# A change to a kernel

A Trainium2 kernel in raw Bass. Each change is traced through the code before it is run; then its result is given, and at the end why.

## The inputs

The reference program's inputs, by name, type and shape:

~~~text
x: float32 [4, 128, 128, 128]
L0_conv_A_kernel: float32 [128, 7, 7]
L0_conv_B_kernel: float32 [128, 7, 7]
L0_conv_gate_A_kernel: float32 [128, 7, 7]
L0_conv_gate_B_kernel: float32 [128, 7, 7]
L0_conv_W_out: float32 [128, 128]
L0_conv_b_out: float32 [128]
L1_conv_wf0: float32 [128, 128]
L1_conv_uf0: float32 [128, 128]
L1_conv_bf0: float32 [128]
L1_conv_wf1: float32 [128, 128]
L1_conv_uf1: float32 [128, 128]
L1_conv_bf1: float32 [128]
L1_conv_wi: float32 [128, 128]
L1_conv_ui: float32 [128, 128]
L1_conv_bi: float32 [128]
L1_conv_wo: float32 [128, 128]
L1_conv_uo: float32 [128, 128]
L1_conv_bo: float32 [128]
L1_conv_wc: float32 [128, 128]
L1_conv_uc: float32 [128, 128]
L1_conv_bc: float32 [128]
~~~

## The kernel

This version passes the check below. Parts that the changes do not touch are left out, as marked.

~~~python
from contextlib import ExitStack
import numpy as np
import concourse.bass as bass
from concourse import mybir
F32 = mybir.dt.float32
F16 = mybir.dt.float16
BF16 = mybir.dt.bfloat16
I32 = mybir.dt.int32
ALU = mybir.AluOpType
ACT = mybir.ActivationFunctionType
P = 128
B, HW, C = 4, 128, 128
T = 8
NT = HW // T
TILES = NT * NT
PH = T * T
K = 7
HALO = K // 2
UP, TP = NT + 2, NT + 1
PLANE = UP * TP
XP = NT * TP + NT
XROW = XP + 1
GC = 4
G = C // GC
GN_EPS = 1e-5
SCAN_EPS = 1e-6
STEPS = 8
PLAIN = 1.0 - 0.5 ** STEPS
SROWS = HW + T - 1
DIAGS = 2 * HW - 1
GATES = ("f0", "f1", "i", "o", "c")
NSIG = 4
NG = len(GATES)
W_EXP = 13
EXPONENT = 0x7F800000
TINY = 2.0 ** -100
CORNER = 2 * K - 1
SLOTS = 4
CONV_RING = 3
STAT_AHEAD = 2
TAPS_A_GROUP = 3
TAP_GROUPS = range(1, 2 + K * K // TAPS_A_GROUP)
W_MAX_GROUP = 19
def hold(engine, sem, value, held):
    engine.wait_ge(sem, value)
    engine.sem_inc(held, 1)
def kept_buffers(nc, ctx):
    def sb(name, shape, dtype=F32):
        return ctx.enter_context(nc.sbuf_tensor(name, shape, dtype))
    return {
        "kernels": sb("kernels", [P, 2, K * K]),
        "tap_sum": sb("tap_sum", [P, 1]),
        "corner_conv": sb("corner_conv", [P, K, K * B]),
        "bias": sb("gate_bias", [P, NG]),
        "ps_scale": sb("ps_scale", [P, 1]),
        "w_split": sb("gate_w_split", [P, 2, 2, NG, P], F16),
        "w_bias": sb("gate_w_bias", [P, NSIG * P], BF16),
        "eye": sb("eye", [P, P]),
    }
def stage1(nc, keep, x_tiles, toeplitz, corner_x, corner_kernels, identity, lstm_w, lstm_b, lstm_b_row, conv_out, stats_out):
    with ExitStack() as ctx:
        def sb(name, shape):
            return ctx.enter_context(nc.sbuf_tensor(name, shape, F32))
        def sem(name):
            return ctx.enter_context(nc.semaphore(name))
        x_in = [sb(f"x_in{s}", [P, GC, B, XROW]) for s in range(SLOTS)]
        toep = [sb(f"toep{s}", [P, GC, 2, P]) for s in range(SLOTS)]
        gate = [sb(f"gate{s}", [P, B * TILES]) for s in range(2)]
        prod = [sb(f"prod{s}", [P, 2, B * TILES]) for s in range(2)]
        soft = [sb(f"soft{s}", [P, 2 * B * TILES]) for s in range(2)]
        all_ones = sb("all_ones", [P, P])
        bn = sb("bn", [P, B, 6])
        mv = sb("mv", [P, B, 2])
        dev = sb("dev", [P, B])
        ssq = sb("ssq", [P, B])
        var_eps = [sb(f"var_eps{s}", [P, B]) for s in range(2)]
        minus_half = sb("minus_half", [P, B])
        shift_scale = [sb(f"shift_scale{s}", [P, 2, B]) for s in range(SLOTS)]
        corner = sb("corner", [P, CORNER, CORNER * B])
        w = sb("gate_w", [P, 2 * NG * P])
        w_abs = sb("gate_w_abs", [P, 2 * NG * P])
        w_max = sb("w_max", [P, 4])
        eye = keep["eye"]
        max_diag = sb("max_diag", [P, P])
        w_scale = sb("w_scale", [P, 1])
        bias_row = sb("gate_bias_row", [P, NSIG * P])
        bias_rest = sb("gate_bias_rest", [P, 2, NSIG * P])
        bias_bf = ctx.enter_context(nc.sbuf_tensor("gate_bias_bf", [P, 3, NSIG * P], BF16))
        conv_ps = [ctx.enter_context(nc.psum_tensor(f"conv_ps{r}", [P, B * TILES], F32)) for r in range(CONV_RING)]
        mean_ps = ctx.enter_context(nc.psum_tensor("mean_ps", [P, 512], F32))
        ssq_ps = ctx.enter_context(nc.psum_tensor("ssq_ps", [P, 512], F32))
# ... lines 92 to 116 left out
        w_loaded = sem("w_loaded")
        prepared = sem("prepared")
        w_part_max = sem("w_part_max")
        w_all_max = sem("w_all_max")
# ... lines 121 to 123 left out
        def _(sp):
            def load(g):
                s = g % SLOTS
                sp.dma_start(x_in[s][:].rearrange("p c b t -> p (c b t)"), x_tiles[g]).then_inc(x_loaded[s], 16)
                sp.dma_start(toep[s][:].rearrange("k c r m -> k (c r m)"), toeplitz[g]).then_inc(toep_loaded[s], 16)
            def store(g):
                s = g % SLOTS
                sp.wait_ge(rstd_ready, g + 1)
                sp.dma_start(stats_out[g:g + 1], shift_scale[s][0:1].rearrange("p k b -> p k b")
                             ).then_inc(stats_stored[s], 16)
                sp.wait_ge(soft_done, g + 1)
                sp.dma_start(conv_out[g * 2:g * 2 + 2].rearrange("q p t -> p q t"),
                             soft[g % 2][:].rearrange("p (q t) -> p q t", q=2)).then_inc(conv_stored[g % 2], 16)
            for g in range(2):
                load(g)
            sp.dma_start(corner[:], corner_x).then_inc(corner_loaded, 16)
            sp.dma_start(keep["kernels"][:], corner_kernels).then_inc(corner_loaded, 16)
            for g in range(2, SLOTS):
                load(g)
            sp.dma_start(w[:], lstm_w).then_inc(w_loaded, 16)
            sp.dma_start(keep["bias"][:], lstm_b).then_inc(w_loaded, 16)
            sp.dma_start(eye[:], identity).then_inc(w_loaded, 16)
            sp.dma_start(bias_row[:], lstm_b_row.partition_broadcast(P)).then_inc(w_loaded, 16)
# ... lines 147 to 175 left out
        def _(pe):
            def sum_of_means(g):
                pe.wait_ge(part_mean, g + 1)
                pe.matmul(mean_ps[:, 0:B], all_ones[:], mv[:, :, 0], start=True, stop=True).then_inc(sum_mean, 1)
            def sum_of_squares(g):
                pe.wait_ge(part_ssq, g + 1)
                pe.matmul(ssq_ps[:, 0:B], all_ones[:], ssq[:], start=True, stop=True).then_inc(sum_ssq, 1)
            def channel(g, c):
                m = g * GC + c
                if m >= CONV_RING:
                    pe.wait_ge(prod_done, m - CONV_RING + 1)
                for bb in range(0, B, 2):
                    for right in range(2):
                        rhs = tiles_of(x_in[g % SLOTS], c, bb, right)
                        mm = pe.matmul(conv_ps[m % CONV_RING][:, bb * TILES:(bb + 2) * TILES],
                                       toep[g % SLOTS][:, c, right, :], rhs, start=(right == 0), stop=(right == 1))
                mm.then_inc(conv_done, 1)
            def spread_weight_max():
                pe.wait_ge(w_part_max, 1)
                pe.matmul(wmax_ps, all_ones[:], max_diag[:], start=True, stop=True).then_inc(w_all_max, 1)
            pe.wait_ge(ones_set, 1)
            for g in range(STAT_AHEAD):
# ... lines 198 to 216 left out
            def sigmoid(g, c):
                m = g * GC + c
                main = slice(c % 2 * PH, c % 2 * PH + PH)
                other = slice(PH - c % 2 * PH, P - c % 2 * PH)
                act.wait_ge(conv_done, m + 1)
                act.activation(gate[c // 2][main], conv_ps[m % CONV_RING][other], ACT.Sigmoid).then_inc(gate_done, 1)
            def exp_log(g):
                act.preload_act_table_set("natural_log_exp_and_others")
                act.wait_ge(abs_done, g + 1)
                act.activation(soft[g % 2][:], soft[g % 2][:], ACT.Exp, scale=-1.0).then_inc(exp_done, 1)
                act.wait_ge(exp_done, g + 1)
                act.activation(soft[g % 2][:], soft[g % 2][:], ACT.Ln, bias=1.0).then_inc(log_done, 1)
# ... lines 229 to 239 left out
        def _(dve):
            def part_means(g):
                s = g % SLOTS
                dve.wait_ge(x_loaded[s], 16 * (g // SLOTS + 1))
                for b in range(B):
                    half = x_in[s][:, :, b, 0:NT * TP].rearrange("p c (u t) -> p c u t", t=TP)
                    op = dve.bn_stats(bn[:, b, :], half[:, :, 0:NT:2, 0:NT])
                op.then_inc(bn_done, 1)
                dve.wait_ge(bn_done, g + 1)
                for b in range(B):
                    op = dve.bn_aggr(mv[:, b, :], bn[:, b, :])
                op.then_inc(part_mean, 1)
            def part_squares(g):
                s = g % SLOTS
                dve.wait_ge(sum_mean, g + 1)
                if g >= SLOTS:
                    dve.wait_ge(normed, g - SLOTS + 1)
                    dve.wait_ge(stats_stored[s], 16 * (g // SLOTS))
                dve.tensor_scalar(shift_scale[s][:, 0, :], mean_ps[:, 0:B], -1.0 / P, None, ALU.mult
                                  ).then_inc(dev_step, 1)
                dve.wait_ge(dev_step, 3 * g + 1)
                dve.tensor_tensor(dev[:], mv[:, :, 0], shift_scale[s][:, 0, :], ALU.add).then_inc(dev_step, 1)
                dve.wait_ge(dev_step, 3 * g + 2)
                dve.tensor_tensor(dev[:], dev[:], dev[:], ALU.mult).then_inc(dev_step, 1)
                dve.wait_ge(dev_step, 3 * g + 3)
                dve.tensor_tensor(ssq[:], dev[:], mv[:, :, 1], ALU.add).then_inc(part_ssq, 1)
            def variance(g):
                dve.wait_ge(sum_ssq, g + 1)
                if g >= 2:
                    dve.wait_ge(rstd_ready, g - 1)
                dve.tensor_scalar(var_eps[g % 2][:], ssq_ps[:, 0:B], 1.0 / P, GN_EPS, ALU.mult, ALU.add
                                  ).then_inc(var_ready, 1)
            def multiply(g, c):
                m = g * GC + c
                main = slice(c % 2 * PH, c % 2 * PH + PH)
                dve.wait_ge(gate_done, m + 1)
                if c == 0 and g >= 2:
                    dve.wait_ge(soft_done, g - 1)
                dve.tensor_tensor(prod[g % 2][main, c // 2], conv_ps[m % CONV_RING][main], gate[c // 2][main], ALU.mult
                                  ).then_inc(prod_done, 1)
            def flat(g):
                return prod[g % 2][:].rearrange("p q t -> p (q t)")
            def absolute(g):
                dve.wait_ge(prod_done, GC * (g + 1))
                if g >= 2:
                    dve.wait_ge(conv_stored[g % 2], 16 * (g // 2))
                dve.tensor_scalar(soft[g % 2][:].bitcast(I32), flat(g).bitcast(I32), 0x7FFFFFFF, None,
                                  ALU.bitwise_and).then_inc(abs_done, 1)
            def softplus(g):
                dve.wait_ge(log_done, g + 1)
                dve.scalar_tensor_tensor(out=soft[g % 2][:], in0=flat(g), scalar=0.0, in1=soft[g % 2][:],
                                         op0=ALU.max, op1=ALU.add).then_inc(soft_done, 1)
            chained = [0]
            def chain(op):
                chained[0] += 1
                op.then_inc(prepared, 1)
                dve.wait_ge(prepared, chained[0])
            def corner_taps(turn):
                acc = keep["corner_conv"]
                if turn == 0:
                    dve.wait_ge(corner_loaded, 32)
                    dve.tensor_reduce(keep["tap_sum"][:], keep["kernels"][:, 1, :], mybir.AxisListType.X, ALU.add)
                for k in range(turn * TAPS_A_GROUP, min((turn + 1) * TAPS_A_GROUP, K * K)):
                    p, q = divmod(k, K)
                    src = corner[:, K - 1 - p:2 * K - 1 - p, (K - 1 - q) * B:(2 * K - 1 - q) * B]
                    tap = keep["kernels"][:, 1, k:k + 1]
                    if k == 0:
                        chain(dve.tensor_scalar(acc[:], src, tap, None, ALU.mult))
                    else:
                        chain(dve.scalar_tensor_tensor(out=acc[:], in0=src, scalar=tap, in1=acc[:],
                                                       op0=ALU.mult, op1=ALU.add))
            def largest_weights():
                dve.wait_ge(w_loaded, 64)
                chain(dve.tensor_scalar(w_abs[:].bitcast(I32), w[:].bitcast(I32), 0x7FFFFFFF, None, ALU.bitwise_and))
                chain(dve.tensor_reduce(w_max[:, 0:1], w_abs[:], mybir.AxisListType.X, ALU.max))
                dve.tensor_scalar(max_diag[:], eye[:], w_max[:, 0:1], None, ALU.mult).then_inc(w_part_max, 1)
                dve.memset(keep["w_bias"][:], 0.0)
            def weight_scale():
                dve.wait_ge(w_all_max, 1)
                op = dve.tensor_reduce(w_max[:, 1:2], wmax_ps, mybir.AxisListType.X, ALU.max)
                op.then_inc(w_max_read, 1)
                dve.wait_ge(w_max_read, 1)
                chain(dve.tensor_scalar(w_max[:, 2:3], w_max[:, 1:2], TINY, None, ALU.max))
                chain(dve.tensor_scalar(w_max[:, 3:4].bitcast(I32), w_max[:, 2:3].bitcast(I32), EXPONENT, None,
                                        ALU.bitwise_and))
                chain(dve.reciprocal(w_max[:, 2:3], w_max[:, 3:4]))
                chain(dve.tensor_scalar(w_scale[:], w_max[:, 2:3], 2.0 ** W_EXP, None, ALU.mult))
                chain(dve.tensor_scalar(keep["ps_scale"][:], w_max[:, 3:4], 2.0 ** -W_EXP, None, ALU.mult))
            def split_weights():
                chain(dve.tensor_scalar(w[:], w[:], w_scale[:, 0:1], None, ALU.mult))
                hi, lo = (keep["w_split"][:, q].rearrange("p a g m -> p (a g m)") for q in range(2))
                chain(dve.tensor_copy(hi, w[:]))
                chain(dve.tensor_tensor(lo, w[:], hi, ALU.subtract))
            def split_bias():
                chain(dve.tensor_scalar(bias_row[:], bias_row[:], w_scale[:, 0:1], None, ALU.mult))
                chain(dve.tensor_copy(bias_bf[:, 0], bias_row[:]))
                chain(dve.tensor_tensor(bias_rest[:, 0], bias_row[:], bias_bf[:, 0], ALU.subtract))
                chain(dve.tensor_copy(bias_bf[:, 1], bias_rest[:, 0]))
                chain(dve.tensor_tensor(bias_rest[:, 1], bias_rest[:, 0], bias_bf[:, 1], ALU.subtract))
                chain(dve.tensor_copy(bias_bf[:, 2], bias_rest[:, 1]))
                for q in range(3):
                    row = slice(32 * q, 32 * q + 1)
                    op = dve.tensor_copy(keep["w_bias"][row, :], bias_bf[row, q])
                chain(op)
            def extra(g):
                if g in TAP_GROUPS:
                    corner_taps(TAP_GROUPS.index(g))
                elif g == W_MAX_GROUP:
                    largest_weights()
                elif g == W_MAX_GROUP + 4:
                    weight_scale()
                elif g == W_MAX_GROUP + 5:
                    split_weights()
                elif g == W_MAX_GROUP + 6:
                    split_bias()
            dve.memset(all_ones[:], 1.0).then_inc(ones_set, 1)
# ... lines 356 to 375 left out
def tiles_of(x, c, b, right):
    rows = x[:, c, b:b + 2, right * TP:(right + NT) * TP].rearrange("p b (u t) -> p b u t", t=TP)
    return rows[:, :, :, 0:NT]
CHUNK = T // 2
CHUNKS = 2 * T
RING = 4
BANKS = 4
UNITS = CHUNKS * CHUNK // 2
S_LEN = (T - 1) * 2 * HW + T - 1 + HW * HW
def corner_phases(chunk):
    i, half = divmod(chunk, 2)
    if i <= HALO:
        th, row = 0, i + HALO
    elif i >= T - HALO:
        th, row = NT - 1, i - (T - HALO)
    else:
        return None
    if half == 0:
        return th, row, 0, HALO, HALO + 1, 0
    return th, row, 1, 0, HALO, NT - 1
def stage2(nc, keep, ln, conv, stats, x_res, w_out, b_out, group_mean, out, x2_last):
    with ExitStack() as ctx:
        def sb(name, shape):
            return ctx.enter_context(nc.sbuf_tensor(name, shape, F32))
        def sem(name):
            return ctx.enter_context(nc.semaphore(name))
# ... lines 402 to 421 left out
        ps = [ctx.enter_context(nc.psum_tensor(f"y_ps{s}", [P, 2 * TILES], F32)) for s in range(BANKS)]
        small_ps = ctx.enter_context(nc.psum_tensor("small_ps", [P, 512], F32))
# ... lines 424 to 452 left out
        IMAGES = 2
        def by_row(pair):
            return pair.rearrange("p j (u t) -> p u j t", t=NT)
        def patches_before(chunk):
            return sum(corner_phases(c) is not None for c in range(chunk))
        PATCHES = patches_before(CHUNKS)
        def target(b, chunk, half):
            i, j = chunk // 2, chunk % 2 * CHUNK + 2 * half
            start = (i + j) * HW + i
            rows = skewed[b % IMAGES][:, start:start + HW * HW].rearrange("p (u r t i) -> p u r t i", r=T, t=NT, i=T)
            return rows[:, :, 0:2, :, 0]
# ... lines 464 to 481 left out
        def _(pe):
            pe.wait_ge(weights_ready, 1)
            pe.matmul(small_ps[:, 0:1], w_plain[:], eps_col[:], start=True, stop=True).then_inc(bias_ps, 1)
            for n in range(B * CHUNKS):
                b, chunk = divmod(n, CHUNKS)
# ... lines 487 to 502 left out
            pe.wait_ge(stat_step, 1)
            pe.matmul(small_ps[:, 4:4 + B], avg[:], mv[:, :, 0], start=True, stop=True).then_inc(stat_ps, 1)
            pe.wait_ge(stat_step, 5)
            pe.matmul(small_ps[:, 8:8 + B], avg[:], dev[:], start=True, stop=True).then_inc(stat_ps, 1)
        @block.gpsimd
        def _(pool):
            pool.memset(minus_half[:], -0.5)
            pool.wait_ge(factor_ready, 1)
            for n in range(B * CHUNKS):
# ... lines 512 to 520 left out
                fac = factor[:, row, col:col + count, b]
                pool.tensor_scalar(cell, cell, SCAN_EPS, None, ALU.add).then_inc(patch, 1)
                pool.wait_ge(patch, k + 1)
                pool.tensor_tensor(cell, cell, fac, ALU.mult).then_inc(patch, 1)
                hold(pool, patch, k + 2, held)
                pool.tensor_scalar(cell, cell, SCAN_EPS, None, ALU.subtract).then_inc(patched, 1)
            pool.wait_ge(var_ready, 1)
            pool.tensor_tensor(ln[:, 1, :], var_eps[:], minus_half[:], ALU.pow).then_inc(ln_ready, 1)
            pool.wait_ge(ln_ready, 1)
            pool.tensor_tensor(ln[:, 0, :], ln[:, 0, :], ln[:, 1, :], ALU.mult).then_inc(ln_ready, 1)
            pool.wait_ge(ln_ready, 2)
        @block.scalar
# ... lines 533 to 568 left out
        def _(dve):
            steps = [0]
            def chain(op):
                steps[0] += 1
                op.then_inc(prep, 1)
                dve.wait_ge(prep, steps[0])
            dve.memset(eps_col[:], SCAN_EPS)
            dve.wait_ge(small_loaded, 48)
            dve.tensor_scalar(w_plain[:], w_raw[:], PLAIN, None, ALU.mult).then_inc(weights_ready, 1)
            dve.wait_ge(gn_loaded, 32)
            chain(dve.tensor_scalar(shift[:], gn[:, 0, :], keep["tap_sum"][:, 0:1], None, ALU.mult))
            by_b = acc[:].rearrange("p i (j b) -> p (i j) b", b=B)
            for b in range(B):
                op = dve.tensor_scalar(by_b[:, :, b], by_b[:, :, b], shift[:, b:b + 1], gn[:, 1, b:b + 1],
                                       ALU.add, ALU.mult)
            op.then_inc(corner_gate, 1)
            dve.wait_ge(corner_sig, 1)
            kern = keep["kernels"][:, 0, :].unsqueeze(2).broadcast_to([P, K * K, B])
            flat = acc[:].rearrange("p i (j b) -> p (i j) b", b=B)
            dve.tensor_tensor(flat, zed[:].rearrange("p (k b) -> p k b", b=B), kern, ALU.mult).then_inc(corner_a, 1)
            dve.wait_ge(corner_sig, 2)
            fac = factor[:].rearrange("p i j b -> p (i j b)")
            chain(dve.tensor_scalar(zed[:], zed[:], 1.0 / PLAIN, None, ALU.mult))
            chain(dve.scalar_tensor_tensor(out=fac, in0=cc[:], scalar=1.0, in1=zed[:], op0=ALU.add, op1=ALU.mult))
            chain(dve.tensor_tensor(cc[:], cc[:], cc[:], ALU.mult))
            chain(dve.tensor_tensor(cc4[:], cc[:], cc[:], ALU.mult))
            chain(dve.scalar_tensor_tensor(out=fac, in0=cc[:], scalar=1.0, in1=fac, op0=ALU.add, op1=ALU.mult))
            dve.scalar_tensor_tensor(out=fac, in0=cc4[:], scalar=1.0, in1=fac, op0=ALU.add, op1=ALU.mult
                                     ).then_inc(factor_ready, 1)
            dve.wait_ge(bias_ps, 1)
            dve.tensor_tensor(bias[:], small_ps[:, 0:1], b_col[:], ALU.add).then_inc(bias_ready, 1)
            dve.wait_ge(bias_ready, 1)
            def bank_stats(b, chunk, half):
                return dve.bn_stats(bn[:, b, 2 * chunk + half, :], target(b, chunk, half))
            def aggregate(b):
                dve.wait_ge(image_stats, b + 1)
                dve.bn_aggr(mv[:, b, :], bn[:, b].rearrange("p n s -> p (n s)")).then_inc(image_aggr, 1)
            for n in range(B * CHUNKS):
                b, chunk = divmod(n, CHUNKS)
                s = n % RING
                if chunk == 0 and b >= IMAGES:
                    dve.wait_ge(stored[b % IMAGES], 16 * 4 * (b // IMAGES))
                dve.wait_ge(x_loaded[s], 16 * (n // RING + 1))
                dve.wait_ge(y_done, n + 1)
                dve.scalar_tensor_tensor(
                    out=target(b, chunk, 0).rearrange("p u j t -> p u (j t)"),
                    in0=ps[2 * n % BANKS][:].rearrange("p (u m) -> p u m", u=NT), scalar=bias[:, 0:1],
                    in1=x_in[s][:, 0:2 * TILES].rearrange("p (u m) -> p u m", u=NT),
                    op0=ALU.add, op1=ALU.add).then_inc(by_vector, 1)
                if chunk:
                    dve.wait_ge(by_scalar, n)
# ... lines 620 to 628 left out
            dve.wait_ge(stat_ps, 1)
            dve.tensor_scalar(ln[:, 0, :], small_ps[:, 4:4 + B], -1.0, None, ALU.mult).then_inc(stat_step, 1)
            dve.wait_ge(stat_step, 2)
            dve.tensor_tensor(dev[:], mv[:, :, 0], ln[:, 0, :], ALU.add).then_inc(stat_step, 1)
            dve.wait_ge(stat_step, 3)
            dve.tensor_tensor(dev[:], dev[:], dev[:], ALU.mult).then_inc(stat_step, 1)
            dve.wait_ge(stat_step, 4)
            dve.tensor_tensor(dev[:], dev[:], mv[:, :, 1], ALU.add).then_inc(stat_step, 1)
            dve.wait_ge(stat_ps, 2)
            dve.tensor_scalar(var_eps[:], small_ps[:, 8:8 + B], GN_EPS, None, ALU.add).then_inc(var_ready, 1)
ROWS = 8
X2_SLOTS = 3
H_SLOTS = 2
NORM_ROW = 1
SPLIT_SLOTS = 4
AHEAD = 3
MERGED = 10
DIRECT = 72
GRID = 1.5 * 2.0 ** 13
BIAS_ROWS = 65
def diagonal(d):
    return max(0, d - (HW - 1)), HW - abs(HW - 1 - d)
def lstm_steps():
    steps, before, last = [], [], {}
    for d in range(DIAGS):
        n = diagonal(d)[1]
        for b0, b1 in [(0, B)] if n <= MERGED else [(0, B // 2), (B // 2, B)]:
            before.append(max(last[b] for b in range(b0, b1)) if d else None)
            steps.append((d, b0, b1))
            for b in range(b0, b1):
                last[b] = len(steps) - 1
    return steps, before
def stage3(nc, prepared, ln, x2_last, out):
    steps, before = lstm_steps()
    last_step_of = {d: k for k, (d, _, _) in enumerate(steps)}
    blocks = [(d0, min(ROWS, DIAGS - d0)) for d0 in range(0, DIAGS, ROWS)]
    with ExitStack() as ctx:
        def sb(name, shape, dtype=F32):
            return ctx.enter_context(nc.sbuf_tensor(name, shape, dtype))
        def sem(name):
            return ctx.enter_context(nc.semaphore(name))
        w_split, w_bias, bias, ps_scale = prepared["w_split"], prepared["w_bias"], prepared["bias"], prepared["ps_scale"]
        ones = sb("ones", [P, 2 * HW], BF16)
        xhat = [sb(f"xhat{s}", [P, ROWS, B, HW]) for s in range(X2_SLOTS)]
        h_rows = [sb(f"h_rows{s}", [P, B, ROWS, HW]) for s in range(H_SLOTS)]
        x_split = sb("x_split", [P, SPLIT_SLOTS, 2, B, HW], F16)
        h_split = [sb(f"h_split{s}", [P, 2, B, HW + 2], F16) for s in range(2)]
        hsum = sb("hsum", [P, 2, B, HW], F16)
        cell = [sb(f"cell{s}", [P, B, HW + 2]) for s in range(2)]
        gates = [sb(f"gates{s}", [P, NSIG, 2 * HW]) for s in range(2)]
        kept = [sb(f"kept{s}", [P, 2, 2 * HW]) for s in range(2)]
        kept_sum = [sb(f"kept_sum{s}", [P, 2 * HW]) for s in range(2)]
        cand = [sb(f"cand{s}", [P, 2 * HW]) for s in range(2)]
        new = [sb(f"new{s}", [P, 2 * HW]) for s in range(2)]
        tanh_c = [sb(f"tanh_c{s}", [P, 2 * HW]) for s in range(2)]
        ps = [ctx.enter_context(nc.psum_tensor(f"gates_ps{s}", [P, NG + 1, 2 * HW], F32)) for s in range(2)]
        states_clear = sem("states_clear")
        x2_loaded = [sem(f"x2_loaded{s}") for s in range(X2_SLOTS)]
        x2_stored = sem("x2_stored")
        h_added = [sem(f"h_added{s}") for s in range(H_SLOTS)]
        h_cleared = sem("h_cleared")
        xhat_ready = sem("xhat_ready")
        x_hi_ready = sem("x_hi_ready")
        x_lo_ready = sem("x_lo_ready")
        gates_done = sem("gates_done")
        act_done = sem("act_done")
        cell_done = sem("cell_done")
        h_done = sem("h_done")
        sums_done = sem("sums_done")
        A_STEP, A_SIG, A_CAND, A_TANH = 3, 1, 2, 3
        C_STEP, C_KEPT, C_PAIR, C_CELL = 4, 1, 3, 4
        H_STEP, H_BOTH, H_LO = 3, 2, 3
        def packed(t, k):
            d, b0, b1 = steps[k]
            cols = (b1 - b0) * diagonal(d)[1]
            if len(t.shape) == 3:
                return t[:, :, 0:cols].rearrange("p g (b n) -> p g b n", b=b1 - b0)
            return t[:, 0:cols].rearrange("p (b n) -> p b n", b=b1 - b0)
        def columns(t, k):
            d, b0, b1 = steps[k]
            return t[:, 0:(b1 - b0) * diagonal(d)[1]]
        def x_row(k):
            d, b0, b1 = steps[k]
            i0, n = diagonal(d)
            return xhat[d // ROWS % X2_SLOTS][:, d % ROWS, b0:b1, i0:i0 + n]
        def x_half(k, half):
            d, b0, b1 = steps[k]
            i0, n = diagonal(d)
            return x_split[:, d % SPLIT_SLOTS, half, b0:b1, i0:i0 + n]
        def summed(k):
            d = steps[k][0] + 1
            return d < DIAGS and not MERGED < diagonal(d)[1] <= DIRECT
        def rounded_product(k):
            return steps[k][0] + 1 < DIAGS and not summed(k)
        def h_at(k):
            return H_STEP * k + (2 if rounded_product(k) else 1)
        def high_at(k):
            return H_STEP * k + (1 if rounded_product(k) else 2)
        def sums_through(k):
            return sum(summed(q) for q in range(k + 1))
        def alternate(k):
            return k + 1 < len(steps) and before[k + 1] is not None and before[k + 1] < k
        block = ctx.enter_context(nc.Block())
        def span(blk):
            d0, rows = blocks[blk]
            if d0 < HW:
                return 0, d0 + rows
            return d0 - (HW - 1), HW
        def h_here(k):
            d, b0, b1 = steps[k]
            i0, n = diagonal(d)
            return h_rows[d // ROWS % H_SLOTS][:, b0:b1, d % ROWS, i0:i0 + n]
        def last_of_block(blk):
            d0, rows = blocks[blk]
            return last_step_of[d0 + rows - 1]
        @block.sync
        def _(sp):
            def load(blk):
# ... lines 747 to 749 left out
                if blk >= X2_SLOTS:
                    sp.wait_ge(x_lo_ready, last_of_block(blk - X2_SLOTS) + 1)
                if blk >= HW // ROWS:
                    turned = blk - HW // ROWS
                    sp.wait_ge(h_added[turned % H_SLOTS], 16 * (turned // H_SLOTS + 1))
                r0 = d0 % HW
                for b in range(B - 1):
# ... lines 757 to 769 left out
        def _(pool):
            def clear_left(blk):
                d0, rows = blocks[blk]
                s = blk % H_SLOTS
                if blk >= H_SLOTS:
                    pool.wait_ge(h_added[s], 16 * (blk // H_SLOTS))
                i0, i1 = max(0, diagonal(d0 - H_SLOTS * ROWS)[0]), diagonal(d0 + rows - 1)[0]
                pool.memset(h_rows[s][:, :, :, i0:i1], 0.0).then_inc(h_cleared, 1)
            def add_rows(blk):
                d0, rows = blocks[blk]
                s = blk % H_SLOTS
                r0 = d0 % HW
                pool.wait_ge(h_done, h_at(last_of_block(blk)))
                if blk == 0:
                    pool.wait_ge(x2_stored, 64)
                if blk >= HW // ROWS:
                    turned = blk - HW // ROWS
                    pool.wait_ge(h_added[turned % H_SLOTS], 16 * (turned // H_SLOTS + 1))
                pool.dma_start(out[:, :, r0:r0 + rows, :].rearrange("c b r i -> c b (r i)"),
                               h_rows[s][:, :, 0:rows].rearrange("p b r i -> p b (r i)"), accum_op=ALU.add
                               ).then_inc(h_added[s], 16)
            for s in range(H_SLOTS):
                pool.memset(h_rows[s][:], 0.0).then_inc(h_cleared, 1)
            for blk in range(len(blocks)):
                if blk >= HW // ROWS:
                    clear_left(blk)
                add_rows(blk)
            for s in range(H_SLOTS):
                pool.wait_ge(h_added[s], 16 * sum(blk % H_SLOTS == s for blk in range(len(blocks))))
        @block.tensor
        def _(pe):
            pe.wait_ge(states_clear, 1)
            for k, (d, b0, b1) in enumerate(steps):
                i0, n = diagonal(d)
                gate_ps = {g: packed(ps[k % 2][:, q, :], k) for q, g in enumerate(GATES)}
                def product(g, part, w_half, rhs, start=False, stop=False):
                    return pe.matmul(gate_ps[g], w_split[:, w_half, part, GATES.index(g), :], rhs,
                                     start=start, stop=stop, skip_group_check=True)
                if k >= 2:
                    pe.wait_ge(act_done, A_STEP * (k - 2) + A_CAND)
                for q, g in enumerate(GATES[:NSIG]):
                    pe.matmul(columns(ps[k % 2][:, q, :], k), w_bias[0:BIAS_ROWS, q * P:(q + 1) * P],
                              columns(ones[0:BIAS_ROWS], k), start=(q % 2 == 0), stop=False, skip_group_check=True)
                pe.wait_ge(x_lo_ready, k + 1)
                x_hi, x_lo = x_half(k, 0), x_half(k, 1)
                for g in GATES:
                    product(g, 0, 0, x_hi, start=(g == "c"))
                    product(g, 0, 0, x_lo)
                    product(g, 0, 1, x_hi)
                prev = h_split[(d + 1) % 2]
                if before[k] is not None:
                    pe.wait_ge(h_done, high_at(before[k]))
                up, left = ([prev[:, half, b0:b1, i0 + q:i0 + q + n] for half in range(2)] for q in range(2))
                summing = before[k] is not None and summed(before[k])
                cells_of = {"f0": [up], "f1": [left], "i": [up, left], "o": [up, left], "c": [up, left]}
                direct = ("f0", "f1") if summing else ("f0", "f1", "i", "o", "c")
                for g in direct:
                    for hi, _ in cells_of[g]:
                        product(g, 1, 0, hi)
                        product(g, 1, 1, hi)
                if before[k] is not None:
                    pe.wait_ge(h_done, H_STEP * before[k] + H_LO)
                for g in direct:
                    for _, lo in cells_of[g]:
                        done = product(g, 1, 0, lo, stop=(lo is cells_of[g][-1][1]))
                    if g in ("o", "c"):
                        done.then_inc(gates_done, 1)
                if summing:
                    pe.wait_ge(sums_done, sums_through(before[k]))
                    hi, lo = hsum[:, 0, b0:b1, i0:i0 + n], hsum[:, 1, b0:b1, i0:i0 + n]
                    for g in ("i", "o", "c"):
                        product(g, 1, 0, hi)
                        product(g, 1, 1, hi)
                        done = product(g, 1, 0, lo, stop=True)
                        if g != "i":
                            done.then_inc(gates_done, 1)
        @block.scalar
        def _(act):
            def normalise(blk, b):
                d0, rows = blocks[blk]
                c0, c1 = span(blk)
                s = blk % X2_SLOTS
                act.wait_ge(x2_loaded[s], 16 * B * (blk // X2_SLOTS + 1))
                x = xhat[s][:, 0:rows, b, c0:c1]
                act.activation(x, x, ACT.Identity, bias=ln[:, 0, b:b + 1], scale=ln[:, 1, b:b + 1]
                               ).then_inc(xhat_ready, 1)
            def x_high(k):
                act.wait_ge(xhat_ready, B * (steps[k][0] // ROWS + 1))
                act.copy(x_half(k, 0), x_row(k)).then_inc(x_hi_ready, 1)
            act.preload_act_table_set("sigmoid_and_others")
            for b in range(B):
                normalise(0, b)
            for k in range(AHEAD):
                x_high(k)
            for k, (d, b0, b1) in enumerate(steps):
                i0, n = diagonal(d)
                s = k % 2
                if k >= 2:
                    act.wait_ge(h_done, h_at(k - 2))
                act.wait_ge(gates_done, 2 * k + 1)
                cols = (b1 - b0) * n
                act.activation(gates[s][:, :, 0:cols], ps[s][:, 0:NSIG, 0:cols], ACT.Sigmoid,
                               scale=ps_scale[:, 0:1]).then_inc(act_done, 1)
                act.wait_ge(gates_done, 2 * k + 2)
                act.activation(columns(cand[s], k), columns(ps[s][:, NSIG, :], k), ACT.Tanh,
                               bias=bias[:, NSIG:NSIG + 1], scale=ps_scale[:, 0:1]).then_inc(act_done, 1)
                if k + AHEAD < len(steps):
                    x_high(k + AHEAD)
                blk, row = divmod(d, ROWS)
                if b0 == 0 and 0 <= row - NORM_ROW < B and blk + 1 < len(blocks):
                    normalise(blk + 1, row - NORM_ROW)
                act.wait_ge(cell_done, C_STEP * k + C_CELL)
                act.activation(packed(tanh_c[s], k), cell[d % 2][:, b0:b1, 1 + i0:1 + i0 + n], ACT.Tanh
                               ).then_inc(act_done, 1)
        @block.vector
        def _(dve):
            def x_low(k):
                dve.wait_ge(x_hi_ready, k + 1)
                dve.tensor_tensor(x_half(k, 1), x_row(k), x_half(k, 0), ALU.subtract).then_inc(x_lo_ready, 1)
# ... lines 889 to 893 left out
            def kept_parts(k):
                d, b0, b1 = steps[k]
                i0, n = diagonal(d)
                dve.wait_ge(act_done, A_STEP * k + A_SIG)
                up = cell[(d + 1) % 2][:, b0:b1, i0:i0 + n]
                up_left = bass.AP(up.tensor, up.offset, [up.ap[0], [1, 2], *up.ap[1:]])
                dve.tensor_tensor(packed(kept[k % 2], k), packed(gates[k % 2][:, 0:2], k), up_left, ALU.mult
                                  ).then_inc(cell_done, 1)
            def kept_sums(k):
                dve.wait_ge(cell_done, C_STEP * k + C_KEPT)
                dve.tensor_tensor(columns(kept_sum[k % 2], k), columns(kept[k % 2][:, 0], k),
                                  columns(kept[k % 2][:, 1], k), ALU.add).then_inc(cell_done, 1)
            def new_part(k):
                dve.wait_ge(act_done, A_STEP * k + A_CAND)
                dve.tensor_tensor(columns(new[k % 2], k), columns(gates[k % 2][:, 2], k), columns(cand[k % 2], k),
                                  ALU.mult).then_inc(cell_done, 1)
            def cells(k):
                d, b0, b1 = steps[k]
                i0, n = diagonal(d)
                dve.wait_ge(cell_done, C_STEP * k + C_PAIR)
                dve.tensor_tensor(cell[d % 2][:, b0:b1, 1 + i0:1 + i0 + n], packed(kept_sum[k % 2], k),
                                  packed(new[k % 2], k), ALU.add).then_inc(cell_done, 1)
            def h_and_its_high(k):
                d, b0, b1 = steps[k]
                i0, n = diagonal(d)
                here = slice(1 + i0, 1 + i0 + n)
                o, t = packed(gates[k % 2][:, 3], k), packed(tanh_c[k % 2], k)
                dve.wait_ge(act_done, A_STEP * k + A_TANH)
                if rounded_product(k):
                    dve.tensor_tensor(h_split[d % 2][:, 0, b0:b1, here], o, t, ALU.mult).then_inc(h_done, 1)
                blk, row = divmod(d, ROWS)
                if row == 0 and b0 == 0:
                    if blk >= H_SLOTS:
                        dve.wait_ge(h_added[blk % H_SLOTS], 16 * (blk // H_SLOTS))
                    else:
                        dve.wait_ge(h_cleared, blk + 1)
                    if blk >= HW // ROWS:
                        dve.wait_ge(h_cleared, H_SLOTS + blk - HW // ROWS + 1)
                dve.tensor_tensor(h_here(k), o, t, ALU.mult).then_inc(h_done, 1)
                if d + 1 < DIAGS and not rounded_product(k):
                    dve.wait_ge(h_done, h_at(k))
                    dve.tensor_scalar(h_split[d % 2][:, 0, b0:b1, here], h_here(k), GRID, GRID,
                                      ALU.add, ALU.subtract).then_inc(h_done, 1)
            def h_low(k):
                d, b0, b1 = steps[k]
                i0, n = diagonal(d)
                here = slice(1 + i0, 1 + i0 + n)
                if d + 1 < DIAGS:
                    dve.wait_ge(h_done, H_STEP * k + H_BOTH)
                    dve.tensor_tensor(h_split[d % 2][:, 1, b0:b1, here], h_here(k),
                                      h_split[d % 2][:, 0, b0:b1, here], ALU.subtract).then_inc(h_done, 1)
            def h_sums(k):
                d, b0, b1 = steps[k]
                if summed(k):
                    j0, m = diagonal(d + 1)
                    split = h_split[d % 2]
                    dve.wait_ge(h_done, H_STEP * k + H_LO)
                    dve.tensor_tensor(hsum[:, :, b0:b1, j0:j0 + m], split[:, :, b0:b1, j0:j0 + m],
                                      split[:, :, b0:b1, 1 + j0:1 + j0 + m], ALU.add).then_inc(sums_done, 1)
            kept_parts(0)
            for k, (d, _, _) in enumerate(steps):
                if diagonal(d)[1] > MERGED:
                    new_part(k)
                    kept_sums(k)
                else:
                    kept_sums(k)
                    new_part(k)
                cells(k)
                if k + AHEAD < len(steps):
                    x_low(k + AHEAD)
                h_and_its_high(k)
                h_low(k)
                if alternate(k):
                    kept_parts(k + 1)
                    h_sums(k)
                else:
                    h_sums(k)
                    if k + 1 < len(steps):
                        kept_parts(k + 1)
def build(nc, out, x_tiles, toeplitz, x_res, corner_x, corner_kernels, w_out, b_out, group_mean, identity, lstm_w, lstm_b, lstm_b_row):
    conv = nc.dram_tensor("conv_scratch", (G * 2, P, B * TILES), F32, kind="Internal").ap()
    stats = nc.dram_tensor("stats_scratch", (G, 2, B), F32, kind="Internal").ap()
    with ExitStack() as ctx:
        ln = ctx.enter_context(nc.sbuf_tensor("ln", [P, 2, B], F32))
        kept = kept_buffers(nc, ctx)
        stage1(nc, kept, x_tiles, toeplitz, corner_x, corner_kernels, identity, lstm_w, lstm_b, lstm_b_row, conv, stats)
        x2_last = ctx.enter_context(nc.sbuf_tensor("skewed_last", [P, S_LEN], F32))
        stage2(nc, kept, ln, conv.rearrange("q (h ph) (b t) -> (q h) ph b t", h=2, b=B), stats, x_res,
               w_out, b_out, group_mean, out, x2_last)
        stage3(nc, kept, ln, x2_last, out)
def skew_index():
    u, th = np.meshgrid(np.arange(UP), np.arange(TP), indexing="ij")
    return th % NT, (u - th) % NT
def skewed_tiles(x):
    shifted = np.roll(x, (HALO, HALO), (1, 2)).reshape(B, NT, T, NT, T, C)
    th, tw = skew_index()
    tiles = shifted[:, th, :, tw]
    tiles = tiles.reshape(UP, TP, B, T, T, G, GC).transpose(5, 3, 4, 6, 2, 0, 1).reshape(G, PH, GC * B, PLANE)
    out = np.zeros((G, 2, PH, GC * B, XROW), x.dtype)
    for half in range(2):
        out[:, half, :, :, 0:XP] = tiles[..., half * (TP + 1):half * (TP + 1) + XP]
    return out.reshape(G, P, GC * B * XROW)
def toeplitz_of(main, gate):
    out = np.zeros((C, 2, T, T, 2, 2, T, T), main.dtype)
    for down in range(2):
        for i in range(T):
            for io in range(T):
                p = io + 2 * HALO - (T * down + i)
                if not 0 <= p < K:
                    continue
                for right in range(2):
                    for j in range(T):
# ... lines 1006 to 1013 left out
def skewed_residual(x):
    th, tw = skew_index()
    tiles = x.reshape(B, NT, T, NT, T, C)[:, th[:NT, :NT], :, tw[:NT, :NT]]
    pairs = tiles.transpose(2, 5, 3, 4, 0, 1).reshape(B, C, PH // 2, 2, NT, NT)
    return np.ascontiguousarray(pairs.transpose(0, 1, 2, 4, 3, 5).reshape(B, C, PH * TILES))
def corner_region(x):
    at = np.arange(-2 * HALO, 2 * HALO + 1) % HW
    return np.ascontiguousarray(x[:, at][:, :, at].transpose(3, 1, 2, 0).reshape(C, CORNER, CORNER * B))
def unskew(out):
    i = np.arange(HW)
    r = (i[:, None] + i[None, :]) % HW
    return np.ascontiguousarray(out[:, :, r, i[:, None]].transpose(1, 2, 3, 0))
def kernel(**inputs):
    import concourse.bacc as bacc
# ... lines 1028 to 1030 left out
    arrays = {
# ... lines 1032 to 1039 left out
        "identity": np.eye(C, dtype=np.float32),
        "lstm_w": np.stack([np.stack([a[c1 + k + g] for g in GATES], 1) for k in "wu"], 1).reshape(C, -1),
        "lstm_b": np.stack([a[c1 + "b" + g] for g in GATES], 1),
        "lstm_b_row": np.stack([a[c1 + "b" + g] for g in GATES[:NSIG]]).reshape(-1),
# ... lines 1044 to 1046 left out
    args = {k: nc.dram_tensor(k, v.shape, mybir.dt.from_np(v.dtype), kind="ExternalInput").ap()
            for k, v in arrays.items()}
    out = nc.dram_tensor("out", (C, B, HW, HW), F32, kind="ExternalOutput").ap()
# ... lines 1050 to 1053 left out
~~~

## The check

Each version is built for the chip and then run in the instruction-level simulator with its race detector on. The run must end, and the outputs must be finite and agree with the reference within bounds. A version can fail by a data race, a semaphore race, a deadlock, NaN or inf, wrong values, a read of memory that it has not written, or a refusal by the build. The simulator fills memory that was never written with NaN and refuses most reads of bytes that still belong to an earlier tile. The race detector takes semaphore waits and drains, with what follows from them, as order. Queue order serves between TensorE's matmuls and transposes, except in the row-tile case below; on another engine it does not order a compute instruction's write after an earlier compute instruction's read, whatever the distance. It also counts as data races, when nothing orders them, two engines on one PSUM bank and 32-partition quadrant, reads included; two matmuls from different row tiles of one tiling mode into one bank and quadrant; and two Pool instructions in which different Q7 cores both read or both write the same 16 partitions, the cores being counted from each operand's start partition. A wait on an engine's compute instruction covers its earlier compute instructions. Most reads of SBUF or PSUM bytes last written under another tensor's name are refused, padding included.

## Change 1, to the kernel above

~~~diff
--- before.py
+++ after.py
@@ -55,6 +55,7 @@
         "ps_scale": sb("ps_scale", [P, 1]),
         "w_split": sb("gate_w_split", [P, 2, 2, NG, P], F16),
         "w_bias": sb("gate_w_bias", [P, NSIG * P], BF16),
+        "w_full": sb("gate_w_full", [P, NG, P]),
         "eye": sb("eye", [P, P]),
     }
 def stage1(nc, keep, x_tiles, toeplitz, corner_x, corner_kernels, identity, lstm_w, lstm_b, lstm_b_row, conv_out, stats_out):
@@ -329,6 +330,7 @@
                 chain(dve.tensor_scalar(w[:], w[:], w_scale[:, 0:1], None, ALU.mult))
                 hi, lo = (keep["w_split"][:, q].rearrange("p a g m -> p (a g m)") for q in range(2))
                 chain(dve.tensor_copy(hi, w[:]))
+                chain(dve.tensor_copy(keep["w_full"][:].rearrange("p g m -> p (g m)"), w[:, NG * P:2 * NG * P]))
                 chain(dve.tensor_tensor(lo, w[:], hi, ALU.subtract))
             def split_bias():
                 chain(dve.tensor_scalar(bias_row[:], bias_row[:], w_scale[:, 0:1], None, ALU.mult))
@@ -644,6 +646,7 @@
 AHEAD = 3
 MERGED = 10
 DIRECT = 72
+WHOLE = 92
 GRID = 1.5 * 2.0 ** 13
 BIAS_ROWS = 65
 def diagonal(d):
@@ -668,9 +671,12 @@
         def sem(name):
             return ctx.enter_context(nc.semaphore(name))
         w_split, w_bias, bias, ps_scale = prepared["w_split"], prepared["w_bias"], prepared["bias"], prepared["ps_scale"]
+        w_full = prepared["w_full"]
         ones = sb("ones", [P, 2 * HW], BF16)
         xhat = [sb(f"xhat{s}", [P, ROWS, B, HW]) for s in range(X2_SLOTS)]
-        h_rows = [sb(f"h_rows{s}", [P, B, ROWS, HW]) for s in range(H_SLOTS)]
+        h_padded = [sb(f"h_rows{s}", [P, 1 + B * ROWS * HW]) for s in range(H_SLOTS)]
+        h_rows = [t[:, 1:].rearrange("p (b r i) -> p b r i", b=B, r=ROWS) for t in h_padded]
+        h_total = sb("h_total", [P, B, HW])
         x_split = sb("x_split", [P, SPLIT_SLOTS, 2, B, HW], F16)
         h_split = [sb(f"h_split{s}", [P, 2, B, HW + 2], F16) for s in range(2)]
         hsum = sb("hsum", [P, 2, B, HW], F16)
@@ -718,9 +724,19 @@
         def summed(k):
             d = steps[k][0] + 1
             return d < DIAGS and not MERGED < diagonal(d)[1] <= DIRECT
+        def whole(k):
+            return summed(k) and DIRECT < diagonal(steps[k][0] + 1)[1] <= WHOLE
         def rounded_product(k):
             return steps[k][0] + 1 < DIAGS and not summed(k)
+        def neighbours(k):
+            d, b0, b1 = steps[k]
+            j0, m = diagonal(d + 1)
+            t = h_padded[d // ROWS % H_SLOTS]
+            return [t[:, q:q + B * ROWS * HW].rearrange("p (b r i) -> p b r i", b=B, r=ROWS)[:, b0:b1, d % ROWS, j0:j0 + m]
+                    for q in range(2)]
         def h_at(k):
+            if whole(k):
+                return H_STEP * (k + 1)
             return H_STEP * k + (2 if rounded_product(k) else 1)
         def high_at(k):
             return H_STEP * k + (1 if rounded_product(k) else 2)
@@ -816,6 +832,18 @@
                     product(g, 0, 0, x_hi, start=(g == "c"))
                     product(g, 0, 0, x_lo)
                     product(g, 0, 1, x_hi)
+                if before[k] is not None and whole(before[k]):
+                    pe.wait_ge(h_done, H_STEP * (before[k] + 1))
+                    for g, cells in zip(("f0", "f1"), neighbours(before[k])):
+                        pe.matmul(gate_ps[g], w_full[:, GATES.index(g), :], cells,
+                                  start=False, stop=True, skip_group_check=True)
+                    pe.wait_ge(sums_done, sums_through(before[k]))
+                    for g in ("i", "o", "c"):
+                        done = pe.matmul(gate_ps[g], w_full[:, GATES.index(g), :], h_total[:, b0:b1, i0:i0 + n],
+                                         start=False, stop=True, skip_group_check=True)
+                        if g != "i":
+                            done.then_inc(gates_done, 1)
+                    continue
                 prev = h_split[(d + 1) % 2]
                 if before[k] is not None:
                     pe.wait_ge(h_done, high_at(before[k]))
@@ -929,8 +957,8 @@
                         dve.wait_ge(h_cleared, blk + 1)
                     if blk >= HW // ROWS:
                         dve.wait_ge(h_cleared, H_SLOTS + blk - HW // ROWS + 1)
-                dve.tensor_tensor(h_here(k), o, t, ALU.mult).then_inc(h_done, 1)
-                if d + 1 < DIAGS and not rounded_product(k):
+                dve.tensor_tensor(h_here(k), o, t, ALU.mult).then_inc(h_done, H_STEP if whole(k) else 1)
+                if d + 1 < DIAGS and not rounded_product(k) and not whole(k):
                     dve.wait_ge(h_done, h_at(k))
                     dve.tensor_scalar(h_split[d % 2][:, 0, b0:b1, here], h_here(k), GRID, GRID,
                                       ALU.add, ALU.subtract).then_inc(h_done, 1)
@@ -938,13 +966,18 @@
                 d, b0, b1 = steps[k]
                 i0, n = diagonal(d)
                 here = slice(1 + i0, 1 + i0 + n)
-                if d + 1 < DIAGS:
+                if d + 1 < DIAGS and not whole(k):
                     dve.wait_ge(h_done, H_STEP * k + H_BOTH)
                     dve.tensor_tensor(h_split[d % 2][:, 1, b0:b1, here], h_here(k),
                                       h_split[d % 2][:, 0, b0:b1, here], ALU.subtract).then_inc(h_done, 1)
             def h_sums(k):
                 d, b0, b1 = steps[k]
-                if summed(k):
+                if whole(k):
+                    j0, m = diagonal(d + 1)
+                    up, left = neighbours(k)
+                    dve.wait_ge(h_done, H_STEP * (k + 1))
+                    dve.tensor_tensor(h_total[:, b0:b1, j0:j0 + m], up, left, ALU.add).then_inc(sums_done, 1)
+                elif summed(k):
                     j0, m = diagonal(d + 1)
                     split = h_split[d % 2]
                     dve.wait_ge(h_done, H_STEP * k + H_LO)
@@ -963,7 +996,7 @@
                     x_low(k + AHEAD)
                 h_and_its_high(k)
                 h_low(k)
-                if alternate(k):
+                if alternate(k) and not whole(k):
                     kept_parts(k + 1)
                     h_sums(k)
                 else:
~~~

### Trace

1. Hunks in order.
- `kept_buffers`: adds `w_full`, [P, 5, 128] F32, 2560 bytes a partition.
- `split_weights`: one chained copy from `w[:, NG*P:2*NG*P]` into `w_full`.
- Constant `WHOLE = 92`.
- stage3 buffers: `h_rows` becomes the view `t[:, 1:]` of `h_padded`, [P, 1 + 4096]; adds `h_total`, [P, 4, 128].
- Helpers: `whole`, `neighbours`, and a new case in `h_at`.
- Tensor engine: a branch on `whole(before[k])` with five F32 matmuls into the gate PSUM, `gates_done` twice, then `continue`.
- Vector engine: `h_done` rises by 3 at once for whole steps; the high and low splits are skipped; `h_sums` fills `h_total`; `kept_parts(k + 1)` comes after `h_sums` there.

2. Space in stage3, per partition. The kept buffers with `ln` are 392+4+784+20+4+5120+1024+2560+512+32 = 10452 bytes. `skewed_last` has 7*256+7+16384 = 18183 words, 72732 bytes. Stage3 holds ones 512, xhat 49152, h_padded 32776, h_total 2048, x_split 8192, h_split 4160, hsum 2048, cell 4160, gates 8192, kept 4096 and four pairs of 2048, 8192 in all, which makes 123528. The total is 206712 against about 208 KiB, leaving about 6,100. Space does not refuse stage3. Stage2's total cannot be formed from the printed lines; its growth is 2560 bytes.

3. Does `w_full` hold the right weights at the right time? `lstm_w` stacks "w" then "u", each five gates of 128 columns, so columns 640 to 1279 are the recurrent half, matching `w_split[:, :, 1]`. The copy follows the chained scaling by `w_scale`, and `ps_scale` undoes that scale for `w_full` too. The copy is itself chained, and `lo` only reads `w`. This is in order.

4. Which steps are whole? `summed(k)` and 72 < n(d+1) <= 92. On the rising side n(d+1) = d+2, so d = 71..90 with j0 = 0. On the falling side n(d+1) = 254-d, so d = 162..181 with j0 = d-126. Both sides have n > MERGED, so two half steps per diagonal, with b0 = 0 and b0 = 2.

5. Semaphore counts. A normal step gives `h_done` three increments; a whole step gives one of 3, so after step k, the last step apart, the value is 3(k+1) either way. `wait_ge(h_done, H_STEP * (k + 1))` in `h_sums` and in the tensor engine's branch meets exactly that. `h_at(k)` = 3(k+1) serves the scalar wait and `add_rows`. `sums_through` still counts one per summed step. The Trainium skill gives compute semaphores steps of 1; whether an increment of 3 is refused is not shown by any printed line, so nothing rests on it.

6. Could the reordering deadlock? At a whole k, `h_sums(k)` waits for the `h_done` of the product just issued, which depends on `act_done` of k itself. Tensor step k+1 depends on `before[k+1]` = k-1, already summed if it is summed at all. No cycle appears.

7. Are the matmul operands legal? Stationary `w_full[:, g, :]` is 128 by 128 F32, moving at most 2*92 = 184 columns in SBUF, output in one 1 KiB gate region of PSUM. `start=False` adds onto the bias and x products that set the written bits of those columns. "c" was opened by `start=(g == "c")` and sits in its own bank. The accumulation is sound.

8. Is `h_total` overwritten before it is read? Its reader for a diagonal signals `gates_done` on "c"; scalar, then vector, reach the next product of that half only after that. The next sum for those images comes later still, so the read is ordered before it.

9. Do h_rows reads by the tensor engine race with the Pool memset? `clear_left(blk)` follows `add_rows(blk - 1)`, whose wait on `h_done` for the last step of block blk-1 implies the `act_done` and `gates_done` of that step, hence the tensor reads of block blk-2. Closed by `pool.wait_ge(h_done, h_at(last_of_block(blk)))`.

10. Which bytes does `neighbours` read? The q = 1 view starts at padded column 1, as `h_rows`; q = 0 starts at column 0, one element earlier. Falling side, d = 162: j0 = 36, q = 0 reads cells 35..126, q = 1 reads 36..127; row d was written from i0 = 35 to 127. All written.

11. Rising side, first trip, d = 71: block 8, slot 0, row 7, j0 = 0, m = 73. q = 1 reads cells 0..72; 0..71 are the product, 72 is zero from the initial `pool.memset(h_rows[s][:], 0.0)`, since no shorter diagonal wrote it. q = 0 reads cell -1, which is the flat neighbour: row 6, cell 127 of the same image. No diagonal before 127 writes cell 127, so it is the memset zero. Correct value.

12. Next diagonal, d = 72: block 9, slot 1, row 0. For b0 = 0 the q = 0 view begins at 0*1024 + 0*128 + 0 + 0 = column 0 of `h_padded[1]`. Who writes column 0? The memset goes through `h_rows[s][:]`, that is `t[:, 1:]`, columns 1..4096. `h_here` and `clear_left` also go through `h_rows`. The name `h_padded` appears otherwise only in `neighbours`, which reads; the unseen stage3 lines are unchanged by the diff and cannot name it, and any use of `h_rows` there starts at column 1. So column 0 has no writer under this name.

13. Is it really read? n(73) = 74, so the step is whole. `dve.tensor_tensor(h_total..., up, left, ALU.add)` and the "f0" matmul of diagonal 73 both read it for image 0. Image 1 in row 0 reads image 0's row 7 cell 127, which is zeroed; images 2 and 3 similarly. d = 80 (slot 0) and d = 88 (slot 1) would repeat the fault. The bytes are either untouched or left from an earlier stage's tensor under another name; both are refused reads or NaN.

14. Return to normal splitting, briefly: d = 91 writes `h_split` columns 1..92; diagonal 92 reads 0..93, with column 93 untouched since the state clearing. d = 182 writes from cell 55, and diagonal 183 reads from 55. No fault there.

15. Weighing: the read of the pad column at d = 72 is certain on every schedule, and no race, deadlock or space refusal was found before it. The forecast is a stop on an unwritten or foreign pad element; NaN spreading from it is the second possibility.

Verdict before the run: it reads memory that it has not written, or goes out of bounds (chance of passing: 4 in 100).

### Result

The version read memory that it had not written, or went out of bounds.

~~~text
RuntimeError: Attempt to read data for sbuf tensor h_rows1 (id: 83) accessed memory that's potentially conflicting with
  - skewed0 (line 401, 
~~~

## Trying a fix

Steps 12 and 13 found this fault. h_rows1 is the name of h_padded[1], whose column 0 is first read at d = 72; its bytes still belong to stage2's skewed0, entered by the helper at line 401. The message is cut there. The initial memset should cover the pad.

~~~diff
--- before.py
+++ after.py
@@ -806,5 +806,5 @@
                                ).then_inc(h_added[s], 16)
             for s in range(H_SLOTS):
-                pool.memset(h_rows[s][:], 0.0).then_inc(h_cleared, 1)
+                pool.memset(h_padded[s][:], 0.0).then_inc(h_cleared, 1)
             for blk in range(len(blocks)):
                 if blk >= HW // ROWS:
~~~

Each initial memset now writes all 4097 columns of its slot, and the existing h_cleared wait precedes the first product there, so both readers follow through h_done. Later clears and products start at column 1, so the zero stays. Counts and space are unchanged. The remaining risk is a fault hidden behind the first, such as the new F32 matmuls' values or the return to split sums; the traced orders all hold. Chance of passing: 90 in 100.

The patched version passed the check.

The pass confirms that clearing through `h_padded` removes the refused read, and that the change's counts, orders and values meet the check; the patched version was not run on a chip. The patch cures the fault, because the pad now holds the zero that the upper neighbour of cell 0 needs. It gives up nothing of the change and adds no wait. A separate memset of column 0 before the same `h_cleared` increment would serve too.

## Why change 1 failed

The deciding rule comes from the stated check: most reads of SBUF or PSUM bytes last written under another tensor's name are refused. Before the change the recurrent matmuls read `h_split` and `hsum`, never `h_rows`, so no view of `h_rows` began before a row. By the code, a chip would be harmed too (not run): a stale word would stand in for the zero upper neighbour and spread through the recurrence.

The trace in hindsight. Steps 12 and 13 decided it, and both hold. The message settles step 13's choice between untouched bytes and an earlier stage's in favour of the latter. Recounted, 206712 bytes, d = 71..90 and 162..181 and j0 = d-126 hold. The patched version's pass settles for the check step 5's doubt about an increment of 3, and it agrees with the order in steps 6, 8 and 9. Step 12's remark on unseen uses of `h_rows` and step 14's "state clearing" rest on left-out lines.

To carry over. When a buffer gains a pad element so that a shifted view can read one place before the data, check that some write gives the pad the value that the view needs before its first read; a clear through the view that skips the pad does not. Work out the first row and slot whose shifted view lands on the pad.
